# A change to a kernel

A Trainium2 kernel in Tile for eight cores. Each change is traced through the code before it is run; then its result is given, and at the end why.

## The inputs

From the reference program:

~~~python
kernel_name = 'mk_recurrent_d1_jaxref_r4_f56dfe'
_drawn_inputs = setup_float32
def setup_float32(seed: int=0):
    np.random.seed(seed)
    _w = jnp.asarray
    def _L0_attn_setup():
        import jax, jax.numpy as jnp
        import numpy as np
        HEADS = 16
        key = jax.random.key(0)
        ks = jax.random.split(key, 5)
        B, T, D = (2, 512, 512)
        s = 0.02
        return {'x': jax.random.normal(ks[0], (B, T, D), dtype=jnp.float32), 'Wq': jax.random.normal(ks[1], (D, D), dtype=jnp.float32) * s, 'Wk': jax.random.normal(ks[2], (D, D), dtype=jnp.float32) * s, 'Wv': jax.random.normal(ks[3], (D, D), dtype=jnp.float32) * s, 'Wo': jax.random.normal(ks[4], (D, D), dtype=jnp.float32) * s}
    _L0_attn_in = _L0_attn_setup()
    def _L0_ffn_setup():
        import jax, jax.numpy as jnp
        import numpy as np
        LN_EPS = 1e-05
        Q_EPS = 1e-05
        def ternary_quantize(w):
            scale = jnp.mean(jnp.abs(w))
            return jnp.clip(jnp.round(w / (scale + Q_EPS)), -1.0, 1.0)
        def layernorm(x, gamma, beta):
            mu = jnp.mean(x, axis=-1, keepdims=True)
            var = jnp.mean(jnp.square(x - mu), axis=-1, keepdims=True)
            return (x - mu) * jax.lax.rsqrt(var + LN_EPS) * gamma + beta
        key = jax.random.key(0)
        k_x, k_w = jax.random.split(key)
        B, S, D_IN, D_OUT = (4, 512, 512, 512)
        x = jax.random.normal(k_x, (B, S, D_IN), dtype=jnp.float32)
        std = np.sqrt(2.0 / D_OUT).astype(np.float32)
        weight = jax.random.normal(k_w, (D_OUT, D_IN), dtype=jnp.float32) * std
        bias = jnp.zeros((D_OUT,), dtype=jnp.float32)
        ln_gamma = jnp.ones((D_IN,), dtype=jnp.float32)
        ln_beta = jnp.zeros((D_IN,), dtype=jnp.float32)
        return {'x': x, 'weight': weight, 'bias': bias, 'ln_gamma': ln_gamma, 'ln_beta': ln_beta}
    _L0_ffn_in = _L0_ffn_setup()
    _d = {'L0_attn_x': _L0_attn_in['x'], 'L0_attn_Wq': _L0_attn_in['Wq'], 'L0_attn_Wk': _L0_attn_in['Wk'], 'L0_attn_Wv': _L0_attn_in['Wv'], 'L0_attn_Wo': _L0_attn_in['Wo'], 'L0_ffn_weight': _L0_ffn_in['weight'], 'L0_ffn_bias': _L0_ffn_in['bias'], 'L0_ffn_ln_gamma': _L0_ffn_in['ln_gamma'], 'L0_ffn_ln_beta': _L0_ffn_in['ln_beta']}
    _x0 = _d['L0_attn_x']
    _d['L0_attn_x'] = jax.random.normal(jax.random.fold_in(jax.random.key(0), 1), (2, 2048, 512), dtype=_x0.dtype)
    del _x0
    return _d
def setup_float32(seed=0):
    import zlib
    import numpy as np
    out = dict(_drawn_inputs(seed))
    spreads = {'L0_ffn_bias': (0.0, 0.8), 'L0_ffn_ln_gamma': (1.0, 0.6), 'L0_ffn_ln_beta': (0.0, 0.8)}
    factors = {'L0_attn_Wq': 8.0, 'L0_attn_Wk': 8.0}
    for name, (base, spread) in spreads.items():
        noise = np.random.default_rng([zlib.crc32(name.encode()), seed]).standard_normal(out[name].shape)
        drawn = base * np.exp(spread * noise) if base else spread * noise
        out[name] = jnp.asarray(drawn.astype(out[name].dtype))
    for name, factor in factors.items():
        out[name] = (out[name] * factor).astype(out[name].dtype)
    return out
def setup_inputs():
    return {k: jnp.asarray(v).astype(jnp.bfloat16) for k, v in setup_float32(0).items()}
~~~

## The kernel

This version passes the check below.

~~~python
from concourse import bass, mybir
from concourse.replica_groups import get_cc_xor_peer_info
ACT = mybir.ActivationFunctionType
OP = mybir.AluOpType
BF = mybir.dt.bfloat16
F32 = mybir.dt.float32
ENG = mybir.EngineType
N_CORES = 8
GROUPS = [list(range(N_CORES))]
T = 2048
D = 512
P = 128
NT = T // P
DH = 32
VW = 4 * DH
SCALE = 1.0 / (T ** 0.5)
EPS = 1e-5
CHUNKS = [(0, 256), (256, 512), (768, 512), (1280, 512), (1792, 256)]
OWN_TILES = [[0, 4], [1], [2], [3]]
W = 256
NS = T // W
def input_shard_spec():
    eight = ("core_a", "core_b", "hbm")
    return {
        "L0_attn_x": ("core_a", None, None),
        "L0_attn_Wq": (None, eight),
        "L0_attn_Wk": (None, eight),
        "L0_attn_Wv": (None, eight),
    }
def kernel(tc, ins, outs):
    nc = tc.nc
    x, out = ins["L0_attn_x"], outs[0]
    pid = nc.sync.partition_id()
    grp = nc.sync.snap(pid % 4)
    with (
        tc.sbuf_pool(name="const", bufs=1) as cst,
        tc.sbuf_pool(name="data", bufs=1) as dat,
        tc.sbuf_pool(name="work", bufs=2) as wrk,
        tc.sbuf_pool(name="probs", bufs=12) as prb,
        tc.sbuf_pool(name="hold", bufs=7) as hld,
        tc.psum_pool(name="ps_s", bufs=3) as ps_s,
        tc.psum_pool(name="ps_a", bufs=1) as ps_a,
        tc.psum_pool(name="ps_m", bufs=1) as ps_m,
    ):
        def bank(shape, dt, name):
            return ps_m.tile(shape, dt, name=name, tag="bank")
        def evac(on_act, dst, src):
            if on_act:
                nc.scalar.copy(dst, src)
            else:
                nc.vector.tensor_copy(dst, src)
        def own_of(i):
            k = next(k for k, m in enumerate(OWN_TILES) if i in m)
            r0 = sum(CHUNKS[m][1] // 4 for m in OWN_TILES[k] if m < i)
            return k, r0, CHUNKS[i][1] // 4
        xown = [dat.tile([P, D], BF, name=f"xown{k}") for k in range(4)]
        ends = x[:, :, :].rearrange("o (q r) d -> (o q) r d", r=256)[0:8:7, bass.ds(grp * 64, 64), :]
        nc.sync.dma_start(out=xown[0][:], in_=ends)
        for i in (1, 2, 3):
            t0, w = CHUNKS[i]
            src = x[0:1, t0:t0 + w, :][:, bass.ds(grp * P, P), :].rearrange("o p d -> (o p) d")
            nc.sync.dma_start(out=xown[i][:], in_=src)
        wsb = {}
        for name in ("Wk", "Wq", "Wv"):
            w = cst.tile([P, 4, 64], BF, name=f"w_{name}")
            nc.scalar.dma_start(out=w[:], in_=ins[f"L0_attn_{name}"][:, :].rearrange("(k p) c -> p k c", p=P))
            wsb[name] = w
        fw = cst.tile([P, 4, D], BF, name="fw")
        nc.sync.dma_start(out=fw[:], in_=ins["L0_ffn_weight"][:, :].rearrange("(k p) c -> p k c", p=P))
        wo = cst.tile([P, 4, D], BF, name="wo")
        gb = cst.tile([8, P], BF, name="gb")
        brow = cst.tile([1, D], BF, name="brow")
        def late_loads():
            nc.sync.dma_start(out=gb[0:4, :], in_=ins["L0_ffn_ln_gamma"][:].rearrange("(k p) -> k p", p=P))
            nc.sync.dma_start(out=gb[4:8, :], in_=ins["L0_ffn_ln_beta"][:].rearrange("(k p) -> k p", p=P))
            nc.sync.dma_start(out=brow[:], in_=ins["L0_ffn_bias"][:].rearrange("(o d) -> o d", o=1))
            nc.sync.dma_start(out=wo[:], in_=ins["L0_attn_Wo"][:, :].rearrange("(k p) c -> p k c", p=P))
        half = cst.tile([P, 4], F32, name="half")
        nc.gpsimd.memset(half[:], -0.5)
        idn = cst.tile([P, P], BF, name="idn")
        nc.gpsimd.memset(idn[:], 1.0)
        nc.gpsimd.affine_select(out=idn[:], in_=idn[:], pattern=[[-1, P]], base=0, channel_multiplier=1,
                                compare_op=OP.is_equal, fill=0.0)
        ones = cst.tile([1, P], BF, name="ones")
        nc.vector.memset(ones[:], 1.0)
        warm = cst.tile([1, 1], F32, name="warm")
        nc.scalar.activation(warm[:], half[0:1, 0:1], ACT.Exp)
        V = cst.tile([P, NT, VW], BF, name="V")
        fil = cst.tile([P, D], BF, name="fil")
        nc.vector.memset(fil[:], 0.0)
        ones_f = cst.tile([P, P], F32, name="ones_f")
        after = cst.tile([P, NT], BF, name="after")
        one = cst.tile([P, DH], BF, name="one")
        zero = cst.tile([P, D], BF, name="zero")
        vsum = cst.tile([P, NT], F32, name="vsum")
        def late_constants():
            nc.gpsimd.memset(ones_f[:], 1.0)
            nc.gpsimd.memset(one[:], 1.0)
            nc.gpsimd.memset(vsum[:], 0.0)
            nc.gpsimd.iota(after[:], pattern=[[-1, NT]], base=NT - 1, channel_multiplier=0,
                           allow_small_or_imprecise_dtypes=True)
        def spin(n):
            ps = bank([P, D], F32, "spin")
            for _ in range(n):
                nc.tensor.matmul(ps[:], lhsT=fil[:, 0:P], rhs=fil[:], start=True, stop=True)
        stt = [cst.tile([P, 6], F32, name=f"st{k}") for k in range(4)]
        mv = [cst.tile([P, 2], F32, name=f"mv{k}") for k in range(4)]
        rs = [cst.tile([P, 1], F32, name=f"rs{k}") for k in range(4)]
        xn = [dat.tile([P, D], BF, name=f"xn{k}") for k in range(4)]
        xoT = [dat.tile([P, 4, P], BF, name=f"xoT{k}") for k in range(4)]
        def stats(k):
            nc.vector.bn_stats(stt[k][:], xown[k][:])
            nc.vector.bn_aggr(mv[k][:], stt[k][:])
            nc.vector.tensor_scalar_add(rs[k][:], mv[k][:, 1:2], EPS)
            nc.gpsimd.tensor_tensor(rs[k][:], rs[k][:], half[:, 0:1], op=OP.pow)
        def norm(k):
            nc.vector.tensor_scalar(xn[k][:], xown[k][:], mv[k][:, 0:1], rs[k][:, 0:1], OP.subtract, OP.mult)
        def tr_own(k):
            tp = bank([P, 4, P], BF, "tp")
            for d in range(4):
                nc.tensor.transpose(tp[:, d, :], xn[k][:, d * P:(d + 1) * P], idn[:])
            yield 0.3
            evac(True, xoT[k][:], tp[:])
        def send(dst, src, **pattern):
            cc, sems = link
            sem = sems.pop(0)
            inc = cc.remote_dma_broadcast_einops(dst, src, remote_sem=sem, **pattern)
            cc.wait_inc(sem, inc, acquire=[dst])
        def gather(got, rows):
            cc, sems = link
            sem = sems.pop(0)
            for arm in tc.SwitchCoreId([ENG.Pool], n=128):
                rank = arm.logical % N_CORES
                to = [get_cc_xor_peer_info(arm.logical ^ rank ^ r, r, node_id_4=arm.node_id_4) for r in range(N_CORES)]
                if rank:
                    cc.remote_dma(got[rows, rank, :], got[rows, 0, :], remote_sem=sem, pid=to[rank].peer_pid,
                                  routing_id=to[rank].peer_routing_id, dma_engine_mask=to[rank].peer_dma_mask)
                else:
                    total = sum(bin(to[r].peer_dma_mask).count("1") for r in range(1, N_CORES))
                    cc.wait_inc(sem, total, acquire=[got[rows, :, :]])
        xg = [dat.tile([P, N_CORES, 4, w // 4], BF, name=f"xg{i}") for i, (t0, w) in enumerate(CHUNKS)]
        def share(i):
            k, r0, n = own_of(i)
            send(xg[i][:], xoT[k][:, :, r0:r0 + n], repeat="R p k f -> S p R k f")
        qT, kT = {}, {}
        def place(c):
            i = next(i for i, (t0, w) in enumerate(CHUNKS) if t0 <= c * W < t0 + w)
            n = CHUNKS[i][1] // 4
            return i, (c * W - CHUNKS[i][0]) // n, W // n
        def proj_kq(c, name, ps=None, on_act=False):
            i, g0, ng = place(c)
            if ps is None:
                ps = bank([P, W], F32, "proj")[:]
            pz = ps.rearrange("p (g f) -> p g f", g=ng)
            for k in range(4):
                for b in range(2):
                    nc.tensor.matmul(pz[64 * b:64 * b + 64, :, :], lhsT=wsb[name][:, k, :],
                                     rhs=xg[i][:, 4 * b + g0:4 * b + g0 + ng, k, :], start=k == 0, stop=k == 3,
                                     tile_position=(0, 64 * b), skip_group_check=True)
                yield W * 0.00055
            to = kT if name == "Wk" else qT
            to[c] = dat.tile([P, W], BF, name=f"{name}{c}")
            evac(on_act, to[c][:], ps)
        def proj_v(j):
            i, g0, ng = place(j // 2)
            per = ng // 2
            n = P // per
            ps = bank([P, 2, 64], F32, "vps")
            for b in range(2):
                for k in range(4):
                    for u in range(per):
                        g = g0 + (j % 2) * per + u
                        nc.tensor.matmul(ps[u * n:(u + 1) * n, b, :], lhsT=xg[i][:, 4 * b + g, k, :],
                                         rhs=wsb["Wv"][:, k, :], start=k == 0, stop=k == 3,
                                         tile_position=(0, u * n), skip_group_check=True)
                yield 0.16
            nc.vector.tensor_scalar_mul(V[:, j, :], ps[:].rearrange("p b e -> p (b e)"), 0.5)
        mine = [dat.tile([64, 2, w], BF, name=f"mine{i}") for i, (t0, w) in enumerate(CHUNKS)]
        acc, probs, held = {}, {}, {}
        def make_bins(c):
            full = [(j, 0, W) for j in range(2 * c)]
            bins = [[(2 * c, 0, W), (2 * c + 1, P, W - P)]]
            return bins + [full[k:k + 2] for k in range(0, len(full), 2)]
        BINS = [make_bins(c) for c in range(NS)]
        def scores(c, q):
            t0 = c * W
            b = BINS[c][q]
            sc = [ps_s.tile([P, 2, 512], F32, name="sc") for h in range(2)]
            at = 0
            for (j, off, n) in b:
                for g in range(4):
                    r = slice(32 * g, 32 * g + 32)
                    nc.tensor.matmul(sc[g % 2][:, g // 2, at:at + n], lhsT=kT[j // 2][r, j % 2 * P:(j % 2 + 1) * P],
                                     rhs=qT[c][r, off:off + n], start=True, stop=True,
                                     tile_position=(32 * g, 0))
                at += n
            for h in range(2):
                pt = prb.tile([P, 2, 512], BF, name="pt")
                nc.scalar.activation(pt[:, :, 0:at], sc[h][:, :, 0:at], ACT.Exp, scale=SCALE)
                at2 = 0
                for (j, off, n) in b:
                    if j * P >= t0:
                        d = pt[:, :, at2:at2 + P]
                        nc.gpsimd.affine_select(out=d, in_=d, pattern=[[0, 2], [1, P]], base=0,
                                                channel_multiplier=-1, compare_op=OP.is_ge, fill=1.0)
                    at2 += n
                probs[c, q, h] = pt
        def values(c, q):
            b = BINS[c][q]
            last = q == len(BINS[c]) - 1
            if q == 0:
                acc[c] = ps_a.tile([P, 2, W], F32, name="acc")
            ps = acc[c]
            if q == 0:
                for g in range(4):
                    nc.tensor.matmul(ps[32 * g:32 * g + 32, 1, :], lhsT=one[:],
                                     rhs=after[:, 2 * c:2 * c + 2].unsqueeze(2).broadcast_to([P, 2, P]),
                                     start=True, stop=False, tile_position=(0, 32 * g), skip_group_check=True)
            pts = [probs.pop((c, q, h)) for h in range(2)]
            at = 0
            for z, (j, off, n) in enumerate(b):
                for part in range(2):
                    for g in range(4):
                        nc.tensor.matmul(ps[32 * g:32 * g + 32, part, off:off + n],
                                         lhsT=one[:] if part else V[:, j, g * DH:(g + 1) * DH],
                                         rhs=pts[g % 2][:, g // 2, at:at + n], start=False,
                                         stop=last and z == len(b) - 1,
                                         tile_position=(0, 32 * g), skip_group_check=True)
                at += n
            if last:
                if c == NS - 1:
                    for a in range(2):
                        invert(c, acc[c], a)
                        normalise(c, acc[c], a)
                    swap(c)
                else:
                    held[c] = hld.tile([P, 2, W], F32, name="held")
                    nc.vector.tensor_copy(held[c][:], acc.pop(c)[:])
        recvs = [dat.tile([P, N_CORES, w // 4], BF, name=f"recv{i}") for i, (t0, w) in enumerate(CHUNKS)]
        gots = [dat.tile([P, N_CORES, D], BF, name=f"got{k}") for k in range(4)]
        rec = {}
        def invert(c, src, a):
            if a == 0:
                rec[c] = wrk.tile([P, W], F32, name="rec")
            t = slice(a * P, (a + 1) * P)
            nc.vector.reciprocal(rec[c][:, t], src[:, 1, t])
        def normalise(c, src, a):
            i = place(c)[0]
            at = c * W - CHUNKS[i][0] + a * P
            j = 2 * c + a
            for b in range(2):
                r = slice(64 * b, 64 * b + 64)
                nc.vector.scalar_tensor_tensor(mine[i][:, b, at:at + P], src[r, 0, a * P:(a + 1) * P], vsum[r, j:j + 1],
                                         rec[c][r, a * P:(a + 1) * P], op0=OP.add, op1=OP.mult)
        def swap(c):
            i = place(c)[0]
            t0, w = CHUNKS[i]
            if (c + 1) * W == t0 + w:
                send(recvs[i][0:64, :, :], mine[i][:].rearrange("p b (g f) -> p (b g) f", f=w // 4), rearrange="R p S f -> S p R f")
        def release(c):
            h = held.pop(c)
            invert(c, h, 0)
            yield None
            invert(c, h, 1)
            yield None
            i = place(c)[0]
            at = c * W - CHUNKS[i][0]
            o = h[:, 0, :].rearrange("p (a t) -> p a t", t=P)
            nc.gpsimd.tensor_tensor(o, o, vsum[:, 2 * c:2 * c + 2].unsqueeze(2).broadcast_to([P, 2, P]), OP.add)
            for b in range(2):
                r = slice(64 * b, 64 * b + 64)
                nc.gpsimd.tensor_tensor(mine[i][:, b, at:at + W], h[r, 0, :], rec[c][r, :], OP.mult)
            swap(c)
        def tile_sums():
            ps = bank([P, NT], F32, "vs")
            for m in range(NT - 1, 0, -1):
                for g in range(4):
                    nc.tensor.matmul(ps[32 * g:32 * g + 32, 0:m], lhsT=V[:, m, g * DH:(g + 1) * DH], rhs=one[:, 0:m],
                                     start=m == NT - 1, stop=m == 1, tile_position=(0, 32 * g), skip_group_check=True)
            yield 1.0
            nc.vector.tensor_copy(vsum[:, 0:NT - 1], ps[:, 0:NT - 1])
        wqT = cst.tile([P, 4, D], BF, name="wqT")
        wgT = cst.tile([P, 4, D], BF, name="wgT")
        gbT = cst.tile([P, 8], F32, name="gbT")
        betaB = cst.tile([P, 4, P], BF, name="betaB")
        bias2 = cst.tile([P, D], F32, name="bias2")
        wqn = cst.tile([P, 4, D], BF, name="wqn")
        tot = cst.tile([P, 1], F32, name="tot")
        cc2 = cst.tile([P, 4], F32, name="cc2")
        fwf = fw[:].rearrange("p k c -> p (k c)")
        def weight_sum():
            nc.scalar.activation(wqn[:].rearrange("p k c -> p (k c)"), fwf, ACT.Abs, accum_out=tot[:])
        def quantize():
            ps = bank([P, 1], F32, "totp")
            nc.tensor.matmul(ps[:], lhsT=ones_f[:], rhs=tot[:], start=True, stop=True)
            thr = cst.tile([P, 2], F32, name="thr")
            c = 0.5 / (D * D)
            nc.vector.tensor_scalar(thr[:, 0:1], ps[:], c, 0.5 * EPS, OP.mult, OP.add)
            nc.vector.tensor_scalar(thr[:, 1:2], ps[:], -c, -0.5 * EPS, OP.mult, OP.add)
            yield 0.2
            for k in range(4):
                lo = wrk.tile([P, D], BF, name="lo")
                nc.vector.tensor_scalar(lo[:], fw[:, k, :], thr[:, 1:2], None, OP.is_lt)
                nc.vector.scalar_tensor_tensor(wqn[:, k, :], fw[:, k, :], thr[:, 0:1], lo[:], op0=OP.is_gt, op1=OP.subtract)
                yield None
        def gate_terms():
            tg = bank([P, 8], BF, "tg")
            nc.tensor.transpose(tg[:], gb[:], idn[0:8, 0:8])
            yield 0.1
            nc.vector.tensor_copy(gbT[:], tg[:])
            nc.vector.tensor_copy(betaB[:], gbT[:, 4:8].unsqueeze(2).broadcast_to([P, 4, P]))
            den = cst.tile([P, 4], F32, name="den2")
            for k in range(4):
                nc.vector.tensor_scalar(den[:, k:k + 1], mv[k][:, 1:2], 1.0 + EPS, EPS * EPS, OP.mult, OP.add)
            nc.vector.reciprocal(den[:], den[:])
            for k in range(4):
                nc.vector.scalar_tensor_tensor(cc2[:, k:k + 1], mv[k][:, 1:2], EPS, den[:, k:k + 1],
                                               op0=OP.add, op1=OP.mult)
            root = cst.tile([P, 4], F32, name="root")
            nc.gpsimd.memset(root[:], 0.5)
            nc.gpsimd.tensor_tensor(cc2[:], cc2[:], root[:], op=OP.pow)
        def quant_tr(k):
            tp = bank([P, D], BF, "tp")
            for a in range(4):
                nc.tensor.transpose(tp[:, a * P:(a + 1) * P], wqn[:, a, k * P:(k + 1) * P], idn[:])
            yield 0.3
            nc.vector.tensor_copy(wqT[:, k, :], tp[:])
            nc.vector.tensor_scalar(wgT[:, k, :], wqT[:, k, :], gbT[:, k:k + 1], None, OP.mult)
        def gate_bias(z):
            cols = slice(z * 256, (z + 1) * 256)
            ps = bank([P, 256], F32, "bps")
            nc.tensor.matmul(ps[:], lhsT=ones[:], rhs=brow[:, cols], start=True, stop=False)
            for k in range(4):
                nc.tensor.matmul(ps[:], lhsT=betaB[:, k, :], rhs=wqT[:, k, cols], start=False, stop=k == 3)
            yield 0.5
            nc.vector.tensor_copy(bias2[:, cols], ps[:])
        gate = [cst.tile([P, D], F32, name=f"gate{k}") for k in range(4)]
        hs = {}
        def make_gate(a, z):
            cols = slice(z * 256, (z + 1) * 256)
            ps = bank([P, 256], F32, "hps")
            for k in range(4):
                nc.tensor.matmul(ps[:], lhsT=xoT[a][:, k, :], rhs=wgT[:, k, cols], start=k == 0, stop=k == 3)
            yield 0.5
            if z == 0:
                hs[a] = wrk.tile([P, D], F32, name="h")
            nc.vector.scalar_tensor_tensor(hs[a][:, cols], ps[:], cc2[:, a:a + 1], bias2[:, cols], op0=OP.mult, op1=OP.add)
            if z:
                th = wrk.tile([P, D], F32, name="th")
                nc.scalar.activation(th[:], hs[a][:], ACT.Tanh, scale=0.5)
                yield None
                yield None
                nc.vector.scalar_tensor_tensor(gate[a][:], th[:], 1.0, hs[a][:], op0=OP.add, op1=OP.mult)
        def deliver(i, z):
            t0, w = CHUNKS[i]
            own, r0, n = own_of(i)
            rows = slice(r0, r0 + n)
            cols = slice(z * 256, (z + 1) * 256)
            recv, got = recvs[i], gots[own]
            if z == 0:
                nc.vector.tensor_copy(recv[64:P, 0::2, :], recv[0:64, 1::2, :])
            ps = bank([P, 256], F32, "ops")
            for k in range(4):
                nc.tensor.matmul(ps[rows, :], lhsT=recv[:, 2 * k, :], rhs=wo[:, k, cols], start=k == 0, stop=k == 3,
                                 tile_position=(0, r0), skip_group_check=True)
            yield 0.5
            sg = wrk.tile([P, 256], F32, name="sg")
            nc.vector.tensor_tensor(sg[rows, :], ps[rows, :], gate[own][rows, cols], OP.mult)
            nc.vector.tensor_tensor(got[rows, 0, cols], sg[rows, :], xown[own][rows, cols], OP.add)
            if z == 0:
                return
            gather(got, rows)
            for b in range(2):
                dst = out[b, t0:t0 + w, :].rearrange("(g i) d -> i g d", g=4)
                nc.sync.dma_start(out=dst, in_=got[rows, 4 * b:4 * b + 4, :])
        order = [(c, q) for c in range(NS) for q in range(len(BINS[c]))]
        tasks, done, state = [], set(), {"now": 0, "cur": None}
        def task(at, name, f, *a):
            tasks.append((name, at, f, a))
        def start(t):
            tasks.remove(t)
            state["cur"] = (t[0], t[2](*t[3]))
        def piece():
            if state["cur"] is None:
                t = next((t for t in tasks if t[1] <= state["now"]), None)
                if t is None:
                    return
                start(t)
            name, gen = state["cur"]
            for cost in gen:
                if cost is None:
                    return
            done.add(name)
            state["cur"] = None
        def finished(name):
            while name not in done:
                if state["cur"] is None:
                    start(next(t for t in tasks if t[0] == name))
                piece()
        def run(*gens):
            for g in gens:
                for _ in g:
                    pass
        for j in (2, 3):
            task(0, f"v{j}", proj_v, j)
        for n in ("Wk", "Wq"):
            task(1, f"{n}2", proj_kq, 2, n)
        for j in (4, 5):
            task(1, f"v{j}", proj_v, j)
        for c in (3, 4):
            for n in ("Wk", "Wq"):
                task(3, f"{n}{c}", proj_kq, c, n)
        for j in (6, 7, 8, 9):
            task(4, f"v{j}", proj_v, j)
        for c in (5, 6):
            for n in ("Wk", "Wq"):
                task(6, f"{n}{c}", proj_kq, c, n)
        for j in range(10, 16):
            task(7, f"v{j}", proj_v, j)
        task(8, "sums", tile_sums)
        task(8, "gt", gate_terms)
        task(9, "s0", release, 0)
        task(9, "qz", quantize)
        task(10, "s1", release, 1)
        for k in range(4):
            task(10, f"qt{k}", quant_tr, k)
        task(11, "s2", release, 2)
        for z in range(2):
            task(12, f"gb{z}", gate_bias, z)
        for z in range(2):
            task(12, f"g0{z}", make_gate, 0, z)
        for z in range(2):
            task(13, f"d0{z}", deliver, 0, z)
        task(13, "s3", release, 3)
        for z in range(2):
            task(14, f"g1{z}", make_gate, 1, z)
        for z in range(2):
            task(14, f"d1{z}", deliver, 1, z)
        for z in range(2):
            task(17, f"g2{z}", make_gate, 2, z)
        task(17, "s4", release, 4)
        for n in ("Wk", "Wq"):
            task(17, f"{n}7", proj_kq, 7, n)
        for z in range(2):
            task(17, f"g3{z}", make_gate, 3, z)
        for z in range(2):
            task(22, f"d2{z}", deliver, 2, z)
        task(23, "s5", release, 5)
        task(30, "s6", release, 6)
        for z in range(2):
            task(34, f"d3{z}", deliver, 3, z)
        queue = []
        def attend():
            c, q = queue.pop(0)
            for j in {j for j, _, _ in BINS[c][q]} & set(range(2, NT)):
                finished(f"v{j}")
            if (c, q) == order[-1]:
                finished("sums")
            values(c, q)
        link = [None, None]
        shared = [t[:] for t in (*xg, *recvs, *gots)]
        with (
            tc.manual_schedule(engines={ENG.PE, ENG.DVE, ENG.Activation, ENG.Pool}),
            tc.collective(replica_groups=GROUPS, shared_outs=shared, sems=15) as cc,
        ):
            link[:] = cc, list(cc.sems)
            late_constants()
            spin(14)
            stats(0)
            stats(1)
            norm(0)
            run(tr_own(0))
            share(0)
            norm(1)
            run(tr_own(1))
            share(1)
            spin(7)
            weight_sum()
            stats(2)
            stats(3)
            norm(2)
            norm(3)
            u = ps_s.tile([P, 2, 512], F32, name="sc")
            run(proj_kq(0, "Wk", u[:, 0, 0:W], True), proj_kq(0, "Wq", u[:, 1, 0:W]), tr_own(2))
            share(2)
            late_loads()
            for z, (c, q) in enumerate(order):
                state["now"] = z
                if z == 3:
                    nc.vector.memset(zero[:], 0.0)
                    for g in gots:
                        nc.sync.dma_start(out=g[:, 1:N_CORES, :], in_=zero[:].unsqueeze(1).broadcast_to([P, N_CORES - 1, D]))
                if z == 9:
                    for g in gots:
                        nc.vector.memset(g[:, 1, 0:1], 0.0)
                if q == 0 and c > 1:
                    finished(f"Wk{c}")
                    finished(f"Wq{c}")
                scores(c, q)
                queue.append((c, q))
                if z == 0:
                    u = ps_s.tile([P, 2, 512], F32, name="sc")
                    run(proj_kq(1, "Wk", u[:, 0, 0:W]), proj_kq(1, "Wq", u[:, 1, 0:W], True), tr_own(3))
                    share(3)
                    share(4)
                    run(proj_v(0), proj_v(1))
                    continue
                piece()
                if len(queue) > 2:
                    attend()
                piece()
            while queue:
                piece()
                attend()
            for t in list(tasks):
                finished(t[0])
            run(deliver(4, 0), deliver(4, 1))
~~~

## The check

Each version is built for the chip and then run in the instruction-level simulator with its race detector on. The run must end, and the outputs must be finite and agree with the reference within bounds. A version can fail by a data race, a semaphore race, a deadlock, NaN or inf, wrong values, a read of memory that it has not written, or a refusal by the build. The simulator fills memory that was never written with NaN and refuses most reads of bytes that still belong to an earlier tile. Tile gives a tile its slot at its first write; tiles of one tag take their slots in the order in which the code first writes them, while other ready work may be reordered; a deadlock over slots is found when the kernel is built.

## Change 1, to the kernel above

~~~diff
--- before.py
+++ after.py
@@ -120,7 +120,7 @@
             for d in range(4):
                 nc.tensor.transpose(tp[:, d, :], xn[k][:, d * P:(d + 1) * P], idn[:])
             yield 0.3
-            evac(True, xoT[k][:], tp[:])
+            evac(k < 2, xoT[k][:], tp[:])
         def send(dst, src, **pattern):
             cc, sems = link
             sem = sems.pop(0)
@@ -229,6 +229,7 @@
                 at += n
             if last:
                 if c == NS - 1:
+                    finished("sums", *(f"s{e}" for e in range(NS - 1)))
                     for a in range(2):
                         invert(c, acc[c], a)
                         normalise(c, acc[c], a)
@@ -259,10 +260,9 @@
                 send(recvs[i][0:64, :, :], mine[i][:].rearrange("p b (g f) -> p (b g) f", f=w // 4), rearrange="R p S f -> S p R f")
         def release(c):
             h = held.pop(c)
-            invert(c, h, 0)
-            yield None
-            invert(c, h, 1)
-            yield None
+            for a in range(2):
+                invert(c, h, a)
+                yield
             i = place(c)[0]
             at = c * W - CHUNKS[i][0]
             o = h[:, 0, :].rearrange("p (a t) -> p a t", t=P)
@@ -290,24 +290,25 @@
         fwf = fw[:].rearrange("p k c -> p (k c)")
         def weight_sum():
             nc.scalar.activation(wqn[:].rearrange("p k c -> p (k c)"), fwf, ACT.Abs, accum_out=tot[:])
-        def quantize():
+        thr = cst.tile([P, 2], F32, name="thr")
+        def threshold():
             ps = bank([P, 1], F32, "totp")
             nc.tensor.matmul(ps[:], lhsT=ones_f[:], rhs=tot[:], start=True, stop=True)
-            thr = cst.tile([P, 2], F32, name="thr")
             c = 0.5 / (D * D)
             nc.vector.tensor_scalar(thr[:, 0:1], ps[:], c, 0.5 * EPS, OP.mult, OP.add)
             nc.vector.tensor_scalar(thr[:, 1:2], ps[:], -c, -0.5 * EPS, OP.mult, OP.add)
-            yield 0.2
-            for k in range(4):
-                lo = wrk.tile([P, D], BF, name="lo")
-                nc.vector.tensor_scalar(lo[:], fw[:, k, :], thr[:, 1:2], None, OP.is_lt)
-                nc.vector.scalar_tensor_tensor(wqn[:, k, :], fw[:, k, :], thr[:, 0:1], lo[:], op0=OP.is_gt, op1=OP.subtract)
-                yield None
+            yield
+        def quantize(k):
+            lo = wrk.tile([P, D], BF, name="lo")
+            nc.vector.tensor_scalar(lo[:], fw[:, k, :], thr[:, 1:2], None, OP.is_lt)
+            nc.vector.scalar_tensor_tensor(wqn[:, k, :], fw[:, k, :], thr[:, 0:1], lo[:], op0=OP.is_gt, op1=OP.subtract)
+            yield
         def gate_terms():
             tg = bank([P, 8], BF, "tg")
             nc.tensor.transpose(tg[:], gb[:], idn[0:8, 0:8])
-            yield 0.1
+            yield
             nc.vector.tensor_copy(gbT[:], tg[:])
+        def gate_scales():
             nc.vector.tensor_copy(betaB[:], gbT[:, 4:8].unsqueeze(2).broadcast_to([P, 4, P]))
             den = cst.tile([P, 4], F32, name="den2")
             for k in range(4):
@@ -319,6 +320,7 @@
             root = cst.tile([P, 4], F32, name="root")
             nc.gpsimd.memset(root[:], 0.5)
             nc.gpsimd.tensor_tensor(cc2[:], cc2[:], root[:], op=OP.pow)
+            yield
         def quant_tr(k):
             tp = bank([P, D], BF, "tp")
             for a in range(4):
@@ -348,15 +350,17 @@
             if z:
                 th = wrk.tile([P, D], F32, name="th")
                 nc.scalar.activation(th[:], hs[a][:], ACT.Tanh, scale=0.5)
-                yield None
-                yield None
-                nc.vector.scalar_tensor_tensor(gate[a][:], th[:], 1.0, hs[a][:], op0=OP.add, op1=OP.mult)
+                def last():
+                    nc.vector.scalar_tensor_tensor(gate[a][:], th[:], 1.0, hs[a][:], op0=OP.add, op1=OP.mult)
+                    yield
+                side(state["now"] + 2, f"gate{a}", last)
         def deliver(i, z):
             t0, w = CHUNKS[i]
             own, r0, n = own_of(i)
             rows = slice(r0, r0 + n)
             cols = slice(z * 256, (z + 1) * 256)
             recv, got = recvs[i], gots[own]
+            finished(f"g{own}1", f"gate{own}", *(f"s{c}" for c in range((t0 + w) // W) if c < NS - 1))
             if z == 0:
                 nc.vector.tensor_copy(recv[64:P, 0::2, :], recv[0:64, 1::2, :])
             ps = bank([P, 256], F32, "ops")
@@ -374,34 +378,59 @@
                 dst = out[b, t0:t0 + w, :].rearrange("(g i) d -> i g d", g=4)
                 nc.sync.dma_start(out=dst, in_=got[rows, 4 * b:4 * b + 4, :])
         order = [(c, q) for c in range(NS) for q in range(len(BINS[c]))]
-        tasks, done, state = [], set(), {"now": 0, "cur": None}
+        tasks, sides, done, state = [], [], set(), {"now": 0, "cur": None}
         def task(at, name, f, *a):
             tasks.append((name, at, f, a))
-        def start(t):
-            tasks.remove(t)
-            state["cur"] = (t[0], t[2](*t[3]))
+        def side(at, name, f, *a):
+            sides.append((name, at, f, a))
         def piece():
+            t = next((t for t in tasks if t[1] <= state["now"]), None)
+            if t:
+                tasks.remove(t)
+                for _ in t[2](*t[3]):
+                    pass
+                done.add(t[0])
+        def side_piece():
             if state["cur"] is None:
-                t = next((t for t in tasks if t[1] <= state["now"]), None)
+                t = next((t for t in sides if t[1] <= state["now"]), None)
                 if t is None:
                     return
-                start(t)
+                sides.remove(t)
+                state["cur"] = t[0], t[2](*t[3])
             name, gen = state["cur"]
-            for cost in gen:
-                if cost is None:
-                    return
-            done.add(name)
-            state["cur"] = None
-        def finished(name):
-            while name not in done:
-                if state["cur"] is None:
-                    start(next(t for t in tasks if t[0] == name))
-                piece()
+            try:
+                next(gen)
+            except StopIteration:
+                done.add(name)
+                state["cur"] = None
+        def finished(*names):
+            for n in names:
+                if n in done:
+                    continue
+                t = next((t for t in tasks if t[0] == n), None)
+                if t:
+                    tasks.remove(t)
+                    for _ in t[2](*t[3]):
+                        pass
+                    done.add(n)
+                    continue
+                if state["cur"]:
+                    for _ in state["cur"][1]:
+                        pass
+                    done.add(state["cur"][0])
+                    state["cur"] = None
+                    if n in done:
+                        continue
+                t = next(t for t in sides if t[0] == n)
+                sides.remove(t)
+                for _ in t[2](*t[3]):
+                    pass
+                done.add(n)
         def run(*gens):
             for g in gens:
                 for _ in g:
                     pass
-        for j in (2, 3):
+        for j in range(4):
             task(0, f"v{j}", proj_v, j)
         for n in ("Wk", "Wq"):
             task(1, f"{n}2", proj_kq, 2, n)
@@ -412,6 +441,9 @@
                 task(3, f"{n}{c}", proj_kq, c, n)
         for j in (6, 7, 8, 9):
             task(4, f"v{j}", proj_v, j)
+        task(5, "thr", threshold)
+        for k in range(4):
+            side(6, f"qz{k}", quantize, k)
         for c in (5, 6):
             for n in ("Wk", "Wq"):
                 task(6, f"{n}{c}", proj_kq, c, n)
@@ -419,43 +451,25 @@
             task(7, f"v{j}", proj_v, j)
         task(8, "sums", tile_sums)
         task(8, "gt", gate_terms)
-        task(9, "s0", release, 0)
-        task(9, "qz", quantize)
-        task(10, "s1", release, 1)
+        side(11, "gs", gate_scales)
+        for c, z in enumerate((9, 9, 9, 12, 17, 23, 30)):
+            side(z, f"s{c}", release, c)
         for k in range(4):
-            task(10, f"qt{k}", quant_tr, k)
-        task(11, "s2", release, 2)
+            task(11, f"qt{k}", quant_tr, k)
         for z in range(2):
             task(12, f"gb{z}", gate_bias, z)
-        for z in range(2):
-            task(12, f"g0{z}", make_gate, 0, z)
-        for z in range(2):
-            task(13, f"d0{z}", deliver, 0, z)
-        task(13, "s3", release, 3)
-        for z in range(2):
-            task(14, f"g1{z}", make_gate, 1, z)
-        for z in range(2):
-            task(14, f"d1{z}", deliver, 1, z)
-        for z in range(2):
-            task(17, f"g2{z}", make_gate, 2, z)
-        task(17, "s4", release, 4)
         for n in ("Wk", "Wq"):
-            task(17, f"{n}7", proj_kq, 7, n)
-        for z in range(2):
-            task(17, f"g3{z}", make_gate, 3, z)
-        for z in range(2):
-            task(22, f"d2{z}", deliver, 2, z)
-        task(23, "s5", release, 5)
-        task(30, "s6", release, 6)
-        for z in range(2):
-            task(34, f"d3{z}", deliver, 3, z)
+            task(13, f"{n}7", proj_kq, 7, n)
+        for i in range(4):
+            for z in range(2):
+                task((13, 14, 17, 19)[i], f"g{i}{z}", make_gate, i, z)
+            for z in range(2):
+                task((16, 18, 23, 34)[i], f"d{i}{z}", deliver, i, z)
         queue = []
         def attend():
             c, q = queue.pop(0)
-            for j in {j for j, _, _ in BINS[c][q]} & set(range(2, NT)):
+            for j in {j for j, _, _ in BINS[c][q]}:
                 finished(f"v{j}")
-            if (c, q) == order[-1]:
-                finished("sums")
             values(c, q)
         link = [None, None]
         shared = [t[:] for t in (*xg, *recvs, *gots)]
@@ -475,13 +489,12 @@
             run(tr_own(1))
             share(1)
             spin(7)
-            weight_sum()
             stats(2)
             stats(3)
             norm(2)
             norm(3)
-            u = ps_s.tile([P, 2, 512], F32, name="sc")
-            run(proj_kq(0, "Wk", u[:, 0, 0:W], True), proj_kq(0, "Wq", u[:, 1, 0:W]), tr_own(2))
+            run(proj_kq(0, "Wk", ps_s.tile([P, 2, 512], F32, name="sc")[:, 0, 0:W], True),
+                proj_kq(0, "Wq", ps_a.tile([P, 2, W], F32, name="acc")[:, 0, :]), tr_own(2))
             share(2)
             late_loads()
             for z, (c, q) in enumerate(order):
@@ -499,19 +512,20 @@
                 scores(c, q)
                 queue.append((c, q))
                 if z == 0:
-                    u = ps_s.tile([P, 2, 512], F32, name="sc")
-                    run(proj_kq(1, "Wk", u[:, 0, 0:W]), proj_kq(1, "Wq", u[:, 1, 0:W], True), tr_own(3))
+                    weight_sum()
+                    run(proj_kq(1, "Wk", ps_s.tile([P, 2, 512], F32, name="sc")[:, 0, 0:W]),
+                        proj_kq(1, "Wq", ps_a.tile([P, 2, W], F32, name="acc")[:, 0, :]), tr_own(3))
                     share(3)
                     share(4)
-                    run(proj_v(0), proj_v(1))
                     continue
                 piece()
+                side_piece()
                 if len(queue) > 2:
                     attend()
                 piece()
             while queue:
                 piece()
+                side_piece()
                 attend()
-            for t in list(tasks):
-                finished(t[0])
+            finished(*(t[0] for t in tasks + sides))
             run(deliver(4, 0), deliver(4, 1))
~~~

### Trace

1. The diff in order:
   - `tr_own` evacuates on ScalarE only for k<2, otherwise on VectorE.
   - `values` for c=7 forces "sums" and s0..s6.
   - `release` is a loop over a with bare yields.
   - `quantize` splits into `threshold` (bank tag, writes `thr`) and `quantize(k)` (reads `thr`, writes `wqn`). `thr` becomes a tile made outside both.
   - `gate_terms` splits off `gate_scales`.
   - `make_gate` registers `gate{a}` as a side job. `deliver` forces its predecessors.
   - `piece` runs a whole task. `side_piece` advances one side job by one yield. `finished` takes several names.
   - The task tables are reordered.
   - `Wq` projections 0 and 1 use the `acc` tag in `ps_a`. `weight_sum` moves to z=0, and `proj_v` 0 and 1 become tasks.

2. `evac(k < 2, ...)`: `tensor_copy` from PSUM `tp` (BF) to SBUF `xoT`. The Trainium skill's PSUM page lets VectorE read PSUM at any dtype, and the output is in SBUF. Legal.

3. `ps_a` reuse: `ps_a.tile([P, 2, W], F32, name="acc")` is 2*256*4 = 2048 B, one bank, same shape as before. First writes in order are Wq0, Wq1 (z=0), then acc[0] (first attended at z=2). Both projections are evacuated inside `run`, before the next tile of the tag is written, so slot waits point backwards. In acc, `start=True` on part 1 clears the bits of each quadrant's whole bank, and part 0's `start=False` then overwrites. The earlier projection's bits are therefore harmless.

4. Order table. Bin counts are c+1, so c=0 has z 0; c=1 has 1-2; c=2 has 3-5; c=3 has 6-9; c=4 has 10-14; c=5 has 15-20; c=6 has 21-27; c=7 has 28-35. `if len(queue) > 2: attend()` makes iteration z attend to order[z-2]. So held[c] exists after z = 2, 4, 7, 11, 16, 22, 29. Releases are due at 9, 9, 9, 12, 17, 23, 30, each later. `deliver` at 16, 18, 23, 34 forces up to s0, s2, s4, s6, all with held present. No KeyError arises.

5. Does each side job follow the task that produces its input? The old list was one FIFO; now two lists run independently. Tasks ahead of thr in list order: v0-v3, Wk2, Wq2, v4, v5, Wk3, Wq3, Wk4, Wq4, v6-v9. That is 16 tasks, and "thr" is the 17th although due at 5, because `next((t for t in tasks if t[1] <= state["now"]), None)` takes the first due entry in list order.

6. By hand. z=0 ends in `continue`, so no pieces run.
   - z=1: v0, v1.
   - z=2: v2, v3; attend (0,0) needs v0, v1, both done.
   - z=3: `finished` forces Wk2, Wq2; then v4, v5; attend (1,0) needs v2, v3.
   - z=4: Wk3, Wq3.
   - z=5: Wk4, Wq4; attend (2,0) needs v4, v5, done.
   - z=6: forced Wk3, Wq3 are already done. First `piece()` runs v6.

7. At z=6 `side_piece()` comes next. The first side with due time <= 6 is `qz0`, from `side(6, f"qz{k}", quantize, k)`. `next(gen)` runs the body up to its yield. It emits `nc.vector.tensor_scalar(lo[:], fw[:, k, :], thr[:, 1:2], None, OP.is_lt)` and the `scalar_tensor_tensor` that reads `thr[:, 0:1]`. Thirteen of the 16 tasks ahead of thr have run: 2 forced, 10 in z=1..5, and v6.

8. When is `thr` written? Remaining: v7 (z=6, second piece), v8 and v9 (z=7), then thr as z=8's first piece. Does anything pull it forward? `finished` is called at z=6 only on Wk3/Wq3 and on attend's v0, v1. `quantize` itself has no `finished("thr")`. Does anything else write those bytes? `thr` is declared by `cst.tile([P, 2], F32, name="thr")` and only `threshold` writes it; `late_constants` memsets `ones_f`, `one` and `vsum`, not `thr`.

9. Could the scheduler move `threshold` earlier? VectorE is listed in `tc.manual_schedule`, and the instructions that touch `thr` are all VectorE. The tracked dependency between the qz0 read and the later write is a write-after-read, which keeps the read first. So qz0 reads bytes that nothing has written, on every schedule. The tile has no slot at that point either, since a slot comes at the first write.

10. The remaining side jobs. qz1 starts at z=8 after thr, qz2 at z=10, qz3 at z=12 and is marked done at z=13. Tasks continue: z=8 Wk5; z=9 Wq5, Wk6; z=10 Wq6, v10; z=11 v11, v12; z=12 v13, v14; z=13 v15, sums; z=14 gt, qt0. The side gs starts at z=14, after gt's piece, so `gbT` is written before `betaB` reads it. qt0 follows all four qz. s0 starts at z=16, after sums at z=13, so `vsum` is not read while still zero. Only qz0 is out of order.

11. `weight_sum` at z=0 still precedes thr (z=8) and qz0's overwrite of `wqn`. `late_loads` has already been issued, so gt has `gb`.

12. `make_gate`'s side: g{a}1 registers `gate{a}`, and `deliver` forces `g{own}1` before `gate{own}`, so the name is in sides, current or done. No side body calls `finished`, so draining `state["cur"]` never re-enters a running generator. In the last `finished`, the names of `tasks + sides` are taken once. A gate job added later by a forced task would not be in that list, but d30 and d31 force gate3 and the earlier delivers force theirs. `deliver(4, 0)` forces gate0, already done.

13. Weighing: the unordered producer for qz0 is certain, because it is fixed by Python emission order. How it surfaces is less sure. The direct form is a read of never-written memory in `thr`; a slot complaint or deadlock at the build is a weaker possibility. NaN thresholds would make the comparisons false, so NaN itself need not spread. The forecast is failure by a read of memory that was never written.

Verdict before the run: it reads memory that it has not written, or goes out of bounds (chance of passing: 3 in 100).

### Result

The version read memory that it had not written, or went out of bounds.

~~~text
concourse.bass_interp.WorkerFailure: Worker process crashed during simulation: 1 (exit code 1), 2 (exit code 1), 3 (exit code 1), 4 (exit code 1), 5 (exit code 1), 6 (exit code 1), 8 (exit code 1)
Worker 1 raised RuntimeError: Attempt to read data for sbuf tensor thr_203 (id: 75) accessed memory that's uninitialized
(The other workers' errors are in this exception's `raised`, and on stderr.)
~~~

## Trying a fix

Steps 7 to 9 found it: `thr_203` is the tile `thr`, which `qz0` reads at z=6 while `threshold` is emitted at z=8. Worker 1's line names it. The repair must order `quantize` after `thr`; a call of `finished` there does not depend on due times.

~~~diff
--- before.py
+++ after.py
@@ -300,4 +300,5 @@
             yield
         def quantize(k):
+            finished("thr")
             lo = wrk.tile([P, D], BF, name="lo")
             nc.vector.tensor_scalar(lo[:], fw[:, k, :], thr[:, 1:2], None, OP.is_lt)
~~~

`qz0` now pulls `thr` out of `tasks` at z=6, after `weight_sum`, without draining the running side job. Later tasks move one piece earlier: `sums` and `gt` land at z=13, `gs` and `qt0` at z=14, behind `qz3` at z=12; `gb0` comes at z=16. The 15 semaphores still match five shares, five swaps and five gathers. The remaining risk is a race or slot fault that the crash hid; a pass is likely. Chance of passing: 88 in 100.

The patched version passed the check.

The run confirms that `finished("thr")` in `quantize` removes the read of unwritten memory and that no second fault hid behind it in the simulator; the patched version was not run on a chip. The patch cures the fault. It gives up only the place of "thr" behind v7, v8 and v9. `release`, `gate_scales`, `quant_tr`, `gate_bias` and `make_gate` still rely on list order; the same call would tie each to the named jobs that it reads from (`held`, which `release` also reads, is written by `values` and not by a named job).

## Why change 1 failed

Bytes must be written before an instruction such as this compare reads them, and that is the checker's rule. What is written first here is fixed by the order in which the Python code emits the two jobs. In the passing kernel one generator computed `thr` and then ran the comparisons for all four k, so no queue could part them.

A chip would be harmed (not run): VectorE would compare `fw[:, 0, :]` with whatever SBUF bytes lay there, `qz0` never runs again, and a quarter of the ternary weights would rest on a stray threshold.

The trace in hindsight. Steps 5 to 8 decided it: the position of "thr" in the list, the run by hand to z=6, and the missing `finished("thr")`. They hold on a recount, as do the held times of step 4 and the later side times of step 10, which are for the failing version. In the patched version `gt` moves to z=13, while gs stays at 14 and s0 at 16. The first result settles step 13's doubt about how the fault surfaces: the build finished and the simulator refused the read. Step 13's remark on NaN comparisons stays untested.

To carry over. When one generator is split into jobs on separately drained queues, run both queues by hand as the code drains them, here the first due entry in list order, and do not go by due times alone. At each consumer check that its producer has run or is forced by name.
